# A change to a kernel

A Trainium2 kernel in raw Bass. Each change is traced through the code before it is run; then its result is given, and at the end why.

## The inputs

From the reference program:

~~~python
kernel_name = 'mk_seq_preln_d1_jaxref_r2_728c2d'
_drawn_inputs = setup_inputs
def setup_inputs(seed: int=0):
    np.random.seed(seed)
    _w = jnp.asarray
    def _L0_attn_setup():
        import jax, jax.numpy as jnp
        import numpy as np
        FP32_EPS = 1.1920929e-07
        def rms_norm(x):
            return x * jax.lax.rsqrt(jnp.mean(x * x, axis=-1, keepdims=True) + FP32_EPS)
        key = jax.random.key(seed)
        k1, k2, k3, k4 = jax.random.split(key, 4)
        n_embd, n_qkv = (512, 512)
        B, T = (4, 4096)
        def casted_init(k, out_f, in_f):
            s = 3.0 ** 0.5 * in_f ** (-0.5)
            return jax.random.uniform(k, (out_f, in_f), jnp.float32, -s, s)
        return {'x': jax.random.normal(k1, (B, T, n_embd), jnp.float32), 'w_qkv': casted_init(k2, 3 * n_qkv, n_embd), 'w_swiglu': casted_init(k3, 2 * n_embd, n_qkv), 'w_out': casted_init(k4, n_embd, n_embd)}
    _L0_attn_in = _L0_attn_setup()
    def _L0_ffn_setup():
        import jax, jax.numpy as jnp
        import numpy as np
        E = 8
        K = 2
        B, S, H = (4, 1024, 512)
        key = jax.random.key(seed)
        k1, k2, k3 = jax.random.split(key, 3)
        hidden_states = jax.random.normal(k1, (B, S, H), dtype=jnp.float32)
        weight = jax.random.normal(k2, (E, H, H), dtype=jnp.float32) * 0.02
        bias = jnp.zeros((E, H), dtype=jnp.float32)
        router_weight = jax.random.normal(k3, (E, H), dtype=jnp.float32) * 0.01
        router_bias = jnp.zeros((E,), dtype=jnp.float32)
        return {'hidden_states': hidden_states, 'weight': weight, 'bias': bias, 'router_weight': router_weight, 'router_bias': router_bias}
    _L0_ffn_in = _L0_ffn_setup()
    _d = {'L0_attn_x': _L0_attn_in['x'], 'L0_attn_w_qkv': _L0_attn_in['w_qkv'], 'L0_attn_w_swiglu': _L0_attn_in['w_swiglu'], 'L0_attn_w_out': _L0_attn_in['w_out'], 'L0_ffn_weight': _L0_ffn_in['weight'], 'L0_ffn_bias': _L0_ffn_in['bias'], 'L0_ffn_router_weight': _L0_ffn_in['router_weight'], 'L0_ffn_router_bias': _L0_ffn_in['router_bias']}
    _x0 = _d['L0_attn_x']
    _d['L0_attn_x'] = jax.random.normal(jax.random.fold_in(jax.random.key(seed), 1), (8, 1024, 512), dtype=_x0.dtype)
    del _x0
    return _d
def setup_inputs(seed=0):
    import zlib
    import numpy as np
    out = dict(_drawn_inputs(seed))
    spreads = {'L0_ffn_bias': (0.0, 0.1), 'L0_ffn_router_bias': (0.0, 0.1)}
    factors = {'L0_attn_w_qkv': 2.906}
    for name, (base, spread) in spreads.items():
        noise = np.random.default_rng([zlib.crc32(name.encode()), seed]).standard_normal(out[name].shape)
        drawn = base * np.exp(spread * noise) if base else spread * noise
        out[name] = jnp.asarray(drawn.astype(out[name].dtype))
    for name, factor in factors.items():
        out[name] = (out[name] * factor).astype(out[name].dtype)
    return out
~~~

## The kernel

This version passes the check below. Parts that the changes do not touch are left out, as marked.

~~~python
import numpy as np
import concourse.bass as bass
from concourse import mybir
from contextlib import ExitStack
T = 64
H = 512
E = 8
NP = E * (E - 1) // 2
# ... lines 9 to 15 stand in the diff
LN_EPS = 1e-05
RMS_EPS = 1.1920929e-07
# ... lines 18 to 22 left out
def build_program(nc, x, wq, wk, wv, wu, wg, wo, wm, bm, wr, br, consts, out):
    f32, f32r = mybir.dt.float32, mybir.dt.float32r
    bf16, u32, i32 = mybir.dt.bfloat16, mybir.dt.uint32, mybir.dt.int32
    ALU = mybir.AluOpType
    ACT = mybir.ActivationFunctionType
    AX = mybir.AxisListType
# ... lines 29 to 35 stand in the diff
    xd = x.rearrange("b (t p) h -> (b t) p h", p=128)
    od = out.rearrange("b s h -> (b s) h")
    wmv = wm.rearrange("e (k p) n -> e p k n", p=128)
# ... lines 39 to 46 stand in the diff
    with ctx:
        def sb(name, shape, dt=f32):
            return ctx.enter_context(nc.sbuf_tensor(name, shape, dt))
# ... lines 50 to 53 left out
        B = sb("B", [128, 28 * 512 + 32])
        def blk(n, m=1):
            at = n * 512 + (32 if n >= 18 else 0)
            return B[:, at:at + m * 512]
# ... lines 58 to 62 left out
        X1R = [B[:, 16 * 512 + n * ROW:16 * 512 + (n + 1) * ROW] for n in range(2)]
        X1 = [b_[:, 0:512] for b_ in X1R]
        X2 = [blk(18), blk(19)]
        ST = [blk(20, 4), blk(24, 4)]
# ... lines 67 to 82 stand in the diff
            return F[:, n * 512:(n + 1) * 512], Ff[:, n * 512:(n + 1) * 512]
        def w3(slot, part, k, lo=0, n=512):
            at = slot * 4096 + part * 2048 + k * 512 + lo
            return R[:, at:at + n]
        ident = sb("ident", [128, 128])
        one = sb("one", [128, 1])
        ones = one[:, 0:1].broadcast_to([128, 128])
# ... lines 90 to 97 left out
        tok = sb("tok", [128, T], i32)
# ... lines 99 to 102 left out
        qnum = sb("qnum", [128, NP])
# ... lines 104 to 122 left out
        rtmp = sb("rtmp", [128, 4 * E * BLK])
# ... lines 124 to 128 left out
        tkn, runq, newq = [sb(n, [128, NP]) for n in ("tkn", "runq", "newq")]
        early = sb("early", [128, 2 + NP])
# ... lines 131 to 150 left out
        dpbs = sem("d_pbs")
        dscat = [sem(f"d_scat{n}") for n in range(2)]
        did = [sem(f"d_id{n}") for n in range(2)]
        dwb = [sem(f"d_wb{n}") for n in range(8)]
        dg = [sem(f"d_g{n}") for n in range(NXG)]
# ... lines 156 to 159 left out
        def HS(u):
            at = 6 * 4096 + (u % 4) * 1024
# ... lines 162 to 170 stand in the diff
                    e.wait_ge(s["xs"], i - 2)
                    e.wait_ge(s["xx"], i - 2)
# ... lines 173 to 178 left out
            def store(i):
                e.wait_ge(s["x1"], i + 1)
                e.wait_ge(s["x2n"], i + 1)
                e.dma_start(x1v[i], X1R[i % 2]).then_inc(dx1st[i % 2], 16)
            def pair_bias_load():
                e.wait_ge(s["wlo"], 6)
                for a in range(E - 1):
                    n = E - 1 - a
                    e.dma_start(SU[0][FIRST[a]:FIRST[a] + n, :],
                                bm[a:a + 1, :].broadcast_to([n, H])).then_inc(dpbl, 16)
# ... lines 189 to 195 stand in the diff
                    if a:
                        e.wait_ge(s["ua"], u)
# ... lines 198 to 201 left out
            def unit_store(u):
                a, b, k = UNITS[u]
                e.wait_ge(s["ul"], u + 1)
                at = 6 * 4096 + (u % 4) * 1024
                e.dma_start(pwd[u // 4].rearrange("p (s k n) -> p s k n", s=2, k=4)[:, :, k, :],
                            Rf[:, at:at + 1024].rearrange("p (s n) -> p s n", s=2)).then_inc(dust[u % 4], 16)
            def load_pair(t):
                if t == 0:
                    for u in range(NU - 4, NU):
                        e.wait_ge(dust[u % 4], nth(u, 4))
                    e.wait_ge(dpbs, 16)
                if 2 <= t < 8:
                    e.wait_ge(s[("Km", "Vm", "Qm", "Gm", "Um", "Om")[t - 2]], T)
                if t >= 8:
# ... lines 216 to 229 stand in the diff
            load_w(0)
            load_w(1)
# ... lines 232 to 238 left out
            for o, i_ in ((trib[:, :], consts["tri"]), (oneb[:, :], consts["oneb"]), (revf[:, :], consts["rev"]),
                          (seg[:, :], consts["seg"]), (tok[:, :], consts["tok"]), (q80[:, :], consts["q80"]),
                          (qrow[:, :], consts["qrow"]), (qnum[:, :], consts["qnum"]), (jcol[:, :], consts["jcol"]),
# ... lines 242 to 272 left out
        def pool_program(p):
# ... lines 274 to 299 left out
            def yl(i):
# ... lines 301 to 303 left out
                p.tensor_tensor(fr(3)[0], DD, fr(2)[1], ALU.subtract).then_inc(s["yl"], 1)
            def x2n(i):
# ... lines 306 to 312 left out
                p.tensor_scalar(X2[i % 2], X1[i % 2], nm2[:, r:r + 1], X1R[i % 2][:, 512:513],
                                ALU.add, ALU.mult).then_inc(s["x2n"], 1)
            def pair_bias():
                p.wait_ge(dpbl, 16 * 2 * (E - 1))
                p.tensor_tensor(SU[0][0:NP, :], SU[0][0:NP, :], SU[1][0:NP, :], ALU.add).then_inc(s["pb"], 1)
            def unit_add(u):
# ... lines 319 to 322 left out
                if u == 0:
                    p.wait_ge(dpbs, 16)
                if u >= 2:
                    p.wait_ge(s["ul"], u - 1)
                p.tensor_tensor(SU[u % 2], UA[:, k * 512:(k + 1) * 512], UB[u % 2], ALU.add).then_inc(s["ua"], 1)
            def unit_lo(u):
                hi, lo = HS(u)
                p.wait_ge(s["uh"], u + 1)
                p.tensor_tensor(lo, SU[u % 2], hi.bitcast(f32), ALU.subtract).then_inc(s["ul"], 1)
            def place(t):
                if t % BLK == 0:
                    p.wait_ge(s["rt"], placed[t // BLK])
                if t == 0:
# ... lines 336 to 345 stand in the diff
                                     bass.IndirectOffsetOnAxis(ap=rowi[0:nj, 0:1], axis=0)).then_inc(did[late], 16)
# ... lines 347 to 363 stand in the diff
                p.wait_ge(s["ya"], J + 1)
                p.indirect_dma_start(od, bass.IndirectOffsetOnAxis(ap=idx[:, J:J + 1], axis=0), YO[J % 3], None,
                                     bounds_check=T * 128 - 1, oob_is_err=False).then_inc(dout[J % 3], 16)
# ... lines 367 to 369 left out
            sent = 0
            for i in range(T):
                rms(i, 0)
                if i:
                    yl(i - 1)
                rms(i, 1)
                if i + 2 < T:
# ... lines 377 to 380 left out
                    pair_bias()
                for u in units(i - 1):
# ... lines 383 to 415 stand in the diff
                a.wait_ge(dw[c], 16)
                a.activation(R[:, c * 4096:c * 4096 + 2048], home[c], ACT.Copy).then_inc(s["whi"], 1)
            def unit_hi(u):
                hi, lo = HS(u)
# ... lines 420 to 422 left out
                a.activation(hi, SU[u % 2], ACT.Copy).then_inc(s["uh"], 1)
            def xh(i):
                a.wait_ge(s["XT"], i + 1)
                if i:
                    a.wait_ge(s["Qm"], i)
                a.activation(fr(0)[0], pX[:, :], ACT.Copy).then_inc(s["xh"], 1)
            def sq(i, j):
                r = i % NSR
                a.wait_ge(s["Km" if j == 0 else "Qm"], i + 1)
                if i >= NSR:
                    a.wait_ge(s[f"ra{j}"], i - NSR + 1)
                if i >= 2:
                    a.wait_ge(s["s1"], i - 1)
# ... lines 436 to 458 left out
            def yh(i):
                a.wait_ge(s["y"], i + 1)
                if i:
                    a.wait_ge(s["Um"], i)
                a.activation(fr(2)[0], DD, ACT.Copy).then_inc(s["yh"], 1)
            def th(i):
                a.wait_ge(s["Gm"], i + 1)
                if i:
                    a.wait_ge(s["s1"], i)
# ... lines 468 to 484 left out
            def gh(J):
                a.wait_ge(s["GT"], J + 1)
# ... lines 487 to 493 stand in the diff
                if J == 0:
                    a.wait_ge(s["ul"], NU)
                elif J == 1:
                    a.wait_ge(s["s1"], T)
                else:
                    a.wait_ge(s["GT"], J - 1)
                a.activation(XN[J % 2], XG[J % NXG][:, 0:512], ACT.Identity, scale=XG[J % NXG][:, 512:513],
                             bias=XG[J % NXG][:, 513:514]).then_inc(s["xn"], 1)
# ... lines 502 to 505 left out
            for i in range(T):
# ... lines 507 to 528 left out
                    split_hi(3)
                if i == 1:
# ... lines 531 to 545 stand in the diff
            x2t(Z)
            gh(2)
            lt(Z)
            for J in range(3, NJ):
                if J == EARLY:
                    a.wait_ge(s["rt"], tab_done[1])
                if J == 3:
                    xn(J)
                gh(J)
                if J + 1 < NJ:
                    xn(J + 1)
        def vector_program(v):
            def stat(i):
                r = i % NSR
                v.wait_ge(dx[i % 3], nth(i, 3))
                if i >= NSR:
                    v.wait_ge(s["xx"], i - NSR + 1)
# ... lines 563 to 566 left out
                v.tensor_scalar(nm[:, r:r + 1], mv[:, r, 0:1], -1.0, None, ALU.mult)
                v.tensor_scalar(pa[:, r, 0:1], mv[:, r, 1:2], LN_EPS, None, ALU.add)
                v.tensor_scalar(pa[:, r, 1:2], mv[:, r, 1:2], Q1, Q0, ALU.mult, ALU.add).then_inc(s["stat"], 1)
            def split_lo(c):
                v.wait_ge(s["whi"], c + 1)
                v.tensor_tensor(R[:, c * 4096 + 2048:c * 4096 + 4096], home[c],
                                Rf[:, c * 4096:c * 4096 + 2048], ALU.subtract).then_inc(s["wlo"], 1)
            def xl(i):
                v.wait_ge(s["xh"], i + 1)
                if i:
                    v.wait_ge(s["Qm"], i)
                v.tensor_tensor(fr(1)[0], pX[:, :], fr(0)[1], ALU.subtract).then_inc(s["xl"], 1)
            def kv(i):
# ... lines 580 to 583 left out
                v.tensor_tensor(KVT, WT, pV[:, :], ALU.mult).then_inc(s["kv"], 1)
# ... lines 585 to 623 left out
            def x1(i):
# ... lines 625 to 638 left out
            def x2l(i):
                v.wait_ge(s["x2t"], i + 1)
                v.tensor_tensor(fr(7)[0], pH[:, :], fr(6)[1], ALU.subtract).then_inc(s["x2l"], 1)
            def lg(i):
                v.wait_ge(s["LTT"], i + 1)
                if i + 4 in RM_I:
                    v.wait_ge(s["RM"], RM_I.index(i + 4) + 1)
                if i + 4 == TT_I:
                    v.wait_ge(s["TT"], 1)
                if i + 4 == IT_I:
                    v.wait_ge(s["IT"], 1)
                v.tensor_reduce(L[:, :, i % (2 * BLK)], pX[:, 256:256 + 2 * E].rearrange("p (s e) -> p e s", e=E),
                                AX.X, ALU.add).then_inc(s["lg"], 1)
            def gl(J):
                v.wait_ge(s["gh"], J + 1)
                v.tensor_tensor(fr(2 * (J % 2) + 1)[0], TA[J % 2][:, :], fr(2 * (J % 2))[1],
                                ALU.subtract).then_inc(s["gl"], 1)
            def xb(J):
                if J == 0:
                    v.wait_ge(s["rt"], tab_done[0])
                if J == EARLY:
                    v.wait_ge(s["rt"], tab_done[1])
                at = v.value_load(tw[0:1, J:J + 1], min_val=0, max_val=7) * 512
                v.wait_ge(dwb[J % 8], 2 * nth(J, 8))
                v.wait_ge(s["xn"], J + 1)
                x1_ = XG[J % NXG][:, 0:512]
                v.tensor_tensor(x1_, x1_, B[:, bass.ds(at, 512)], ALU.add).then_inc(s["xb"], 1)
            def ya(J):
                v.wait_ge(s["MM"], J + 1)
                v.wait_ge(s["xb"], J + 1)
                if J >= 3:
                    v.wait_ge(dout[J % 3], nth(J - 3, 3))
                else:
                    v.wait_ge(s[("den", "y", "HT")[J]], T)
                v.tensor_tensor(YO[J % 3], YB[J % 3][:, :], XG[J % NXG][:, 0:512], ALU.add).then_inc(s["ya"], 1)
            done = [0]
            def ready():
                if done[0]:
                    v.wait_ge(s["rt"], done[0])
                done[0] += 1
            def route(b):
# ... lines 680 to 687 left out
                v.wait_ge(s["lg"], BLK * (b + 1))
                if b == 0:
                    v.wait_ge(dconst[1], 176)
                for Ls, M in ((LL, M1), (en(L2), t1)):
# ... lines 692 to 697 left out
                    v.tensor_reduce(mx, Ls.rearrange("p e t -> p t e"), AX.X, ALU.max).then_inc(s["rt"], 1)
# ... lines 699 to 704 left out
                    v.tensor_tensor(en(t1), en(t1), revb, ALU.mult).then_inc(s["rt"], 1)
                    yield
                    ready()
                    v.tensor_reduce(k1, en(t1).rearrange("p e t -> p t e"), AX.X, ALU.max).then_inc(s["rt"], 1)
# ... lines 709 to 714 left out
                v.tensor_tensor(m12[:, :], M1, t1, ALU.add).then_inc(s["rt"], 1)
                yield
                P3, M3 = en(PM[:, :]), en(m12[:, :])
                for c in range(E - 1):
                    ready()
                    w = E - 1 - c
                    v.tensor_tensor(P3[:, FIRST[c]:FIRST[c] + w, :], M3[:, c:c + 1, :].broadcast_to([128, w, n]),
                                    M3[:, c + 1:E, :], ALU.mult).then_inc(s["rt"], 1)
                    yield
                ready()
                v.tensor_tensor_scan(INC[:, :], seg[:, :], PM[:, :], 0.0, ALU.mult, ALU.add).then_inc(s["rt"], 1)
                yield "ranks"
                ready()
                v.wait_ge(s["RM"], b + 1)
# ... lines 729 to 735 stand in the diff
                ready()
                v.tensor_tensor(CAR[:, :], CAR[:, :], en(INC[:, :])[:, :, n - 1], ALU.add).then_inc(s["rt"], 1)
                yield
                row = rtmp[:, NP * n:NP * n + n]
                ready()
                v.tensor_reduce(row, en(at).rearrange("p q t -> p t q"), AX.X, ALU.add).then_inc(s["rt"], 1)
                yield
                ready()
                v.tensor_copy(pot[:, b * n:(b + 1) * n], row).then_inc(s["rt"], 1)
                yield
            def table(late):
                f, end, beg, c, ge, gb, hold = [rtmp[:, k * 32:k * 32 + NP] for k in range(7)]
                col, sl, fl = [rtmp[:, 224 + k:225 + k] for k in range(3)]
                c3 = rtmp[:, 228:231]
# ... lines 750 to 760 stand in the diff
                yield
                ready()
                v.tensor_scalar(f, f, MAGIC, MAGIC, ALU.add, ALU.subtract).then_inc(s["rt"], 1)
                yield
                if late:
                    ready()
                    v.tensor_tensor(f, f, tkn[:, :], ALU.subtract).then_inc(s["rt"], 1)
                    yield
                    ready()
                    v.tensor_scalar(f, f, 1.0, None, ALU.max).then_inc(s["rt"], 1)
                    yield
                    ready()
                    v.tensor_reduce(col, f, AX.X, ALU.add).then_inc(s["rt"], 1)
                    yield
                    ready()
                    v.tensor_scalar(col, col, -1.0, float(LATE), ALU.mult, ALU.add).then_inc(s["rt"], 1)
                    yield
                    ready()
                    v.tensor_scalar(c, qnum[:, :], col, None, ALU.is_lt).then_inc(s["rt"], 1)
                    yield
                    ready()
                    v.tensor_tensor(f, f, c, ALU.add).then_inc(s["rt"], 1)
                    yield
                    ready()
                    v.tensor_tensor(ge, f, ise, ALU.mult).then_inc(s["rt"], 1)
                    yield
                    ready()
                    v.tensor_tensor(gb, f, ge, ALU.subtract).then_inc(s["rt"], 1)
                    yield
                    ready()
                    v.tensor_tensor_scan(c, ones[:, 0:NP], ge, 0.0, ALU.mult, ALU.add).then_inc(s["rt"], 1)
                    yield
                    ready()
                    v.tensor_tensor_scan(end, ones[:, 0:NP], gb, c[:, NP - 1:NP], ALU.mult, ALU.add).then_inc(s["rt"], 1)
                    yield
                    ready()
                    v.tensor_tensor(c, c, end, ALU.subtract).then_inc(s["rt"], 1)
                    yield
                    ready()
                    v.tensor_tensor(c, c, ise, ALU.mult).then_inc(s["rt"], 1)
                    yield
                    ready()
                    v.tensor_tensor(end, end, c, ALU.add).then_inc(s["rt"], 1)
# ... lines 804 to 806 left out
                    v.tensor_tensor_scan(end, ones[:, 0:NP], f, 0.0, ALU.mult, ALU.add).then_inc(s["rt"], 1)
                    yield
                ready()
                v.tensor_tensor(beg, end, f, ALU.subtract).then_inc(s["rt"], 1)
# ... lines 811 to 813 left out
                    v.tensor_tensor(c, tkn[:, :], beg, ALU.subtract).then_inc(s["rt"], 1)
                    yield
                    ready()
                    v.tensor_tensor(q4[:, 0, :], c, qrow[:, :], ALU.add).then_inc(s["rt"], 1)
# ... lines 818 to 820 left out
                    v.tensor_scalar(c, beg, -1.0, float(EARLY), ALU.mult, ALU.add).then_inc(s["rt"], 1)
# ... lines 822 to 827 left out
                    v.tensor_scalar(ise, tkn[:, :], 0.0, None, ALU.is_gt).then_inc(s["rt"], 1)
                    yield
                    ready()
                    v.tensor_tensor_scan(cume, ones[:, 0:NP], ise, 0.0, ALU.mult, ALU.add).then_inc(s["rt"], 1)
                    yield
                    ready()
                    v.tensor_copy(nrun, cume[:, NP - 1:NP]).then_inc(s["rt"], 1)
                    yield
                    ready()
                    v.tensor_scalar(runq[:, :], cume, 5.0, None, ALU.add).then_inc(s["rt"], 1)
                    yield
                    ready()
                    v.tensor_copy(newq[:, :], ise).then_inc(s["rt"], 1)
                    yield
                    ready()
                    v.tensor_tensor(q4[:, 0, :], qrow[:, :], beg, ALU.subtract).then_inc(s["rt"], 1)
                    yield
                ready()
                v.tensor_copy(q4[:, 1, :], qnum[:, :]).then_inc(s["rt"], 1)
                yield
                ready()
                v.tensor_copy(q4[:, 2, :], runq[:, :]).then_inc(s["rt"], 1)
                yield
                ready()
                v.tensor_scalar(ge, end, jcol[:, 0:1], None, ALU.is_le).then_inc(s["rt"], 1)
                yield
                ready()
                v.tensor_scalar(gb, beg, jcol[:, 0:1], None, ALU.is_le).then_inc(s["rt"], 1)
                yield
                ready()
                v.tensor_tensor(gb, gb, ge, ALU.subtract).then_inc(s["rt"], 1)
                yield
                ready()
                v.tensor_tensor(o4, q4, gb.unsqueeze(1).broadcast_to([128, 3, NP]), ALU.mult).then_inc(s["rt"], 1)
                yield
                ready()
                v.tensor_reduce(c3, o4, AX.X, ALU.add).then_inc(s["rt"], 1)
                yield
                ready()
                v.tensor_tensor(rowi[:, :], c3[:, 0:1], jcol[:, :], ALU.add).then_inc(s["rt"], 1)
# ... lines 868 to 873 left out
                v.tensor_reduce(fl, ge, AX.X, ALU.add).then_inc(s["rt"], 1)
                yield
                ready()
                v.tensor_scalar(sl, c3[:, 2:3], 0.125, 1.0 / 16 - 0.5, ALU.mult, ALU.add).then_inc(s["rt"], 1)
                yield
                ready()
                v.tensor_scalar(sl, sl, MAGIC, MAGIC, ALU.add, ALU.subtract).then_inc(s["rt"], 1)
                yield
                ready()
                v.scalar_tensor_tensor(out=sl, in0=sl, scalar=-8.0, in1=c3[:, 2:3],
                                       op0=ALU.mult, op1=ALU.add).then_inc(s["rt"], 1)
                yield
                ready()
                v.scalar_tensor_tensor(out=col, in0=c3[:, 1:2], scalar=16.0, in1=sl,
                                       op0=ALU.mult, op1=ALU.add).then_inc(s["rt"], 1)
                yield
                ready()
                v.scalar_tensor_tensor(out=col, in0=fl, scalar=8.0, in1=col,
                                       op0=ALU.mult, op1=ALU.add).then_inc(s["rt"], 1)
                yield "rows"
                ready()
                v.wait_ge(s["TT"], 1 + late)
                v.tensor_copy(tc[:, now], pX[0:1, 288:288 + nj]).then_inc(s["rt"], 1)
                yield
                ready()
                v.tensor_copy(tw[:, now], pX[0:1, 384:384 + nj]).then_inc(s["rt"], 1)
                yield "table"
                ready()
                v.wait_ge(did[late], 16)
                v.tensor_copy(idf[0:nj, :], idi[0:nj, :]).then_inc(s["rt"], 1)
                yield "ids"
                ready()
                v.wait_ge(s["IT"], 1 + late)
                v.tensor_copy(idx[:, now], pX[:, 288:288 + nj]).then_inc(s["rt"], 1)
# ... lines 908 to 920 stand in the diff
                    yield
                    ready()
# ... lines 923 to 941 stand in the diff
                yield from table(1)
# ... lines 943 to 948 stand in the diff
            v.memset(one[:, :], 1.0).then_inc(s["setup"], 1)
            v.memset(zt, T * 128).then_inc(s["setup"], 1)
# ... lines 951 to 957 left out
            v.memset(X1R[0][:, 514:ROW], 0.0)
            v.memset(X1R[1][:, 514:ROW], 0.0)
            routing = [iter(())]
            held = [False]
            def side(m=1):
                for _ in range(m):
                    if not held[0] and next(routing[0], None) in ("ranks", "rows", "table", "ids"):
                        held[0] = True
            for i in range(T):
# ... lines 967 to 973 stand in the diff
                    y_chain(i - 1)
                    side(m)
# ... lines 976 to 978 left out
                if i >= 2:
                    hl(i - 2)
                    if i == IT_I:
                        held[0] = False
                    side(m)
                if i + 2 < T:
# ... lines 985 to 997 left out
                if i >= 4:
# ... lines 999 to 1002 left out
                    if i in (TT_I, IT_I):
                        held[0] = False
                        side(2)
                    side(m)
                if i:
                    hc(i - 1)
                    side(m)
                if i == 0:
                    split_lo(3)
                if i == 1:
                    v.wait_ge(s["wrh"], 1)
                    v.tensor_tensor(wrr[:, :, E:2 * E], wrs[:, :, :], wrf[:, :, 0:E],
# ... lines 1015 to 1045 stand in the diff
        def tensor_program(pe):
            def transposes(dst, src):
# ... lines 1048 to 1050 left out
            def token_mm(bank, slot, hi, lo):
                for k in range(4):
                    th, tl = hi[:, k * 128:(k + 1) * 128], lo[:, k * 128:(k + 1) * 128]
                    pe.matmul(bank[:, :], th, w3(slot, 0, k), start=(k == 0), stop=False)
                    pe.matmul(bank[:, :], th, w3(slot, 1, k), start=False, stop=False)
                    ins = pe.matmul(bank[:, :], tl, w3(slot, 0, k), start=False, stop=(k == 3))
                return ins
            def pe_x(i):
# ... lines 1059 to 1067 left out
                transposes(pX, XS).then_inc(s["XT"], 1)
            def qkv(i):
                pe.wait_ge(s["xl"], i + 1)
                for label, bank, slot, war in (("Km", pK, 0, "scw"), ("Vm", pV, 1, "sckv"), ("Qm", pQ, 2, "den")):
                    if i == 0:
                        pe.wait_ge(s["wlo"], slot + 1)
                    else:
                        pe.wait_ge(s[war], i)
                    token_mm(bank, slot, fr(0)[0], fr(1)[0]).then_inc(s[label], 1)
            def tr(i):
                pe.wait_ge(s["expk"], i + 1)
                transposes(pK, WT).then_inc(s["TW"], 1)
                pe.wait_ge(s["kv"], i + 1)
                transposes(pV, KVT).then_inc(s["TKV"], 1)
                pe.wait_ge(s["expq"], i + 1)
# ... lines 1083 to 1088 stand in the diff
                    pe.wait_ge(s["wlo"], 4)
                token_mm(pG, 3, fr(2)[0], fr(3)[0]).then_inc(s["Gm"], 1)
            def um(i):
# ... lines 1092 to 1095 left out
                token_mm(pU, 4, fr(2)[0], fr(3)[0]).then_inc(s["Um"], 1)
# ... lines 1097 to 1103 left out
            def om(i):
                pe.wait_ge(s["hl"], i + 1)
                if i:
                    pe.wait_ge(s["x1"], i)
# ... lines 1108 to 1116 left out
            def pe_lg(i):
# ... lines 1118 to 1123 left out
                if i + 3 in RM_I:
                    pe.wait_ge(s["rt"], ranks_read[RM_I.index(i + 3)])
# ... lines 1126 to 1138 left out
            def ranks(b):
                n = BLK
                rk = pX[:, 288:288 + NP * n]
# ... lines 1142 to 1148 stand in the diff
                pe.matmul(rk, trib[:, :], PM[:, :], start=True, stop=False)
                pe.matmul(rk, oneb[:, :], CAR[:, :].unsqueeze(2).broadcast_to([128, NP, n]), start=False, stop=False)
                pe.matmul(rk, oneb[:, :], q80[:, :].unsqueeze(2).broadcast_to([128, NP, n]), start=False, stop=False)
                pe.matmul(rk, oneb[:, :], INC[:, :], start=False, stop=True).then_inc(s["RM"], 1)
            def rows(late):
                nj = LATE if late else EARLY
                pe.wait_ge(s["rt"], rows_made[late])
                pe.transpose(pX[0:1, 288:288 + nj], rtmp[0:nj, 224:225], ident[0:nj, 0:nj])
                pe.transpose(pX[0:1, 384:384 + nj], rtmp[0:nj, 225:226], ident[0:nj, 0:nj]).then_inc(s["TT"], 1)
            def ids(late):
                nj = LATE if late else EARLY
                pe.wait_ge(s["rt"], ids_made[late] - 1)
                pe.transpose(pX[:, 288:288 + nj], idf[0:nj, :], ident[0:nj, 0:nj]).then_inc(s["IT"], 1)
            def gt(J):
# ... lines 1163 to 1170 stand in the diff
                    pe.wait_ge(s["rt"], tab_done[0])
                if J == EARLY:
                    pe.wait_ge(s["rt"], tab_done[1])
                at = pe.value_load(tw[0:1, J:J + 1], min_val=0, max_val=7) * 4096
                hi, lo = fr(2 * (J % 2))[0], fr(2 * (J % 2) + 1)[0]
                bank = YB[J % 3]
                pe.wait_ge(dwb[J % 8], 2 * nth(J, 8))
                if J < 3:
                    pe.wait_ge(s[("scw", "sckv", "den")[J]], T)
                else:
                    pe.wait_ge(s["ya"], J - 2)
                pe.wait_ge(s["gl"], J + 1)
                for k in range(4):
                    wh = R[:, bass.ds(at + k * 512, 512)]
                    pe.matmul(bank[:, :], hi[:, k * 128:(k + 1) * 128], wh, start=(k == 0), stop=False)
                    pe.matmul(bank[:, :], lo[:, k * 128:(k + 1) * 128], wh, start=False, stop=False)
                    wl = R[:, bass.ds(at + (2048 + k * 512), 512)]
                    ins = pe.matmul(bank[:, :], hi[:, k * 128:(k + 1) * 128], wl, start=False, stop=(k == 3))
                ins.then_inc(s["MM"], 1)
            pe_x(0)
            for i in range(T):
# ... lines 1192 to 1204 left out
                if i in RM_I:
                    ranks(RM_I.index(i))
                if i == TT_I:
                    rows(0)
                if i == IT_I:
                    ids(0)
                if i:
                    um(i - 1)
                if i >= 3:
# ... lines 1214 to 1242 stand in the diff
                if J == TT_J:
# ... lines 1244 to 1253 stand in the diff
        block = ctx.enter_context(nc.Block())
        @block.sync
        def _(e):
            sync_program(e)
        @block.gpsimd
        def _(e):
            pool_program(e)
        @block.scalar
        def _(e):
            scalar_program(e)
        @block.vector
        def _(e):
            vector_program(e)
        @block.tensor
        def _(e):
            tensor_program(e)
# ... lines 1270 to 1276 stand in the diff
        arrays[name] = a
        aps[name] = nc.dram_tensor(name, a.shape, mybir.dt.from_np(a.dtype), kind="ExternalInput").ap()
# ... lines 1279 to 1283 left out
    q = np.arange(NP, dtype=np.float32)
    seg = np.ones((128, NP, BLK), np.float32)
    seg[:, :, 0] = 0
    consts = {
# ... lines 1288 to 1295 left out
        "qnum": give("c_qnum", np.tile(q, (128, 1))),
# ... lines 1297 to 1310 left out
~~~

## The check

Each version is built for the chip and then run in the instruction-level simulator with its race detector on. The run must end, and the outputs must be finite and agree with the reference within bounds. A version can fail by a data race, a semaphore race, a deadlock, NaN or inf, wrong values, a read of memory that it has not written, or a refusal by the build. The simulator fills memory that was never written with NaN and refuses most reads of bytes that still belong to an earlier tile. The race detector takes semaphore waits and drains, with what follows from them, as order. Queue order serves between TensorE's matmuls and transposes, except in the row-tile case below; on another engine it does not order a compute instruction's write after an earlier compute instruction's read, whatever the distance. It also counts as data races, when nothing orders them, two engines on one PSUM bank and 32-partition quadrant, reads included; two matmuls from different row tiles of one tiling mode into one bank and quadrant; and two Pool instructions in which different Q7 cores both read or both write the same 16 partitions, the cores being counted from each operand's start partition. A wait on an engine's compute instruction covers its earlier compute instructions. Most reads of SBUF or PSUM bytes last written under another tensor's name are refused, padding included.

## Change 1, to the kernel above

~~~diff
--- before.py
+++ after.py
@@ -9,7 +9,7 @@
 PAIRS = [(a, b) for a in range(E) for b in range(a + 1, E)]
 FIRST = [0] + [sum(E - 1 - c for c in range(a + 1)) for a in range(E - 1)]
 BLK = 8
-EARLY = 20
+EARLY = 18
 LATE = T + NP - 1 - EARLY
 STRIDE = 10240
 ROW = 528
@@ -29,7 +29,8 @@
     NB = T // BLK
     NJ = EARLY + LATE
     Z = T - 1
-    EB = NB - 2
+    EB = NB - 3
+    ET = BLK * (EB + 1)
     UNITS = [(a, b, k) for a, b in PAIRS for k in range(4)]
     NU = len(UNITS)
     U0 = 4
@@ -39,8 +40,8 @@
     slots = [wk, wv, wq, wg, wu, wo]
     x1d = nc.dram_tensor("x1_scratch", [T * 128, ROW], f32).ap()
     x1v = x1d.rearrange("(t p) h -> t p h", p=128)
-    pwd = nc.dram_tensor("pair_weights", [NP, 128, 4096], f32).ap()
-    pbd = nc.dram_tensor("pair_biases", [NP, H], f32).ap()
+    pwd = nc.dram_tensor("pair_weights", [NP + 1, 128, 4096], f32).ap()
+    pbd = nc.dram_tensor("pair_biases", [NP + 1, H], f32).ap()
     ixd = nc.dram_tensor("token_scratch", [NP * STRIDE, 1], i32).ap()
     ixr = ixd.rearrange("(r c) o -> r (c o)", c=128)
     ctx = ExitStack()
@@ -67,16 +68,16 @@
         UA = blk(20, 4)
         UB = [blk(24), blk(25)]
         SU = [blk(26), blk(27)]
-        NXG = 5
-        at0 = 20 * 512 + 32
-        XG = [B[:, at0 + n * ROW:at0 + (n + 1) * ROW] for n in range(NXG)]
-        at0 += NXG * ROW
-        idx = B[:, at0:at0 + NJ].bitcast(u32)
-        at0 = 27 * 512 + 32
-        tc, tw = [B[0:1, at0 + n * NJ:at0 + (n + 1) * NJ].bitcast(i32) for n in range(2)]
-        at0 += 2 * NJ
-        idi = B[0:LATE, at0:at0 + 128].bitcast(i32)
-        idf = B[0:LATE, at0 + 128:at0 + 256]
+        tab = sb("tab", [128, 3 * NJ + 256])
+        idx = tab[:, 0:NJ].bitcast(u32)
+        tc, tw = [tab[0:1, (1 + n) * NJ:(2 + n) * NJ].bitcast(i32) for n in range(2)]
+        idi = tab[0:LATE, 3 * NJ:3 * NJ + 128].bitcast(i32)
+        idf = tab[0:LATE, 3 * NJ + 128:3 * NJ + 256]
+        XGA = sb("XGA", [128, 2 * ROW])
+        XG = [XGA[:, n * ROW:(n + 1) * ROW] for n in range(2)]
+        XG += [B[:, 20 * 512 + 32 + n * ROW:20 * 512 + 32 + (n + 1) * ROW] for n in range(5)]
+        XG += [B[:, 12 * 512 + n * ROW:12 * 512 + (n + 1) * ROW] for n in range(3)]
+        NXG = len(XG)
         XN = [blk(26), TH_]
         YO = [CW, CKV, S1]
         def fr(n):
@@ -162,9 +163,11 @@
             return R[:, at:at + 512], R[:, at + 512:at + 1024]
         def units(i):
             return [u for u in (2 * (i - U0), 2 * (i - U0) + 1) if 0 <= u < NU]
-        RM_I = [BLK * b + BLK - 1 + 7 for b in range(NB - 2)] + [BLK * EB + BLK - 1 + 6]
-        TT_I, IT_I = Z - 1, Z
-        RM_J, TT_J, IT_J = 5, 9, 11
+        RM_I = [BLK * b + BLK - 1 + 7 for b in range(NB - 1)]
+        RM_I[EB] -= 1
+        TT_I, IT_I = RM_I[EB] + 3, RM_I[EB] + 4
+        RM_J, TT_J, IT_J = 4, 8, 10
+        NEAR = IT_J + 2
         def sync_program(e):
             def load_x(i):
                 if i >= 3:
@@ -189,7 +192,7 @@
                     e.dma_start(SU[1][FIRST[a]:FIRST[a] + n, :], bm[a + 1:E, :]).then_inc(dpbl, 16)
             def pair_bias_store():
                 e.wait_ge(s["pb"], 1)
-                e.dma_start(pbd, SU[0][0:NP, :]).then_inc(dpbs, 16)
+                e.dma_start(pbd[0:NP, :], SU[0][0:NP, :]).then_inc(dpbs, 16)
             def unit_load(u):
                 a, b, k = UNITS[u]
                 if k == 0 and b == a + 1:
@@ -216,14 +219,14 @@
                     e.wait_ge(s["MM"], t - 7)
                     e.wait_ge(s["xb"], t - 7)
                 code = e.value_load(tc[0:1, t:t + 1], min_val=0, max_val=NP * 16 - 1)
-                slot, new, pair = code % 8, (code // 8) % 2, code // 16
+                slot, new, pair = code & 7, (code >> 3) & 1, code >> 4
                 e.dma_start(Rf[:, bass.ds(slot * 4096, 4096)],
                             pwd[bass.ds(pair, 1), :, :].rearrange("o p n -> p (o n)"),
                             cond=new, max_dma_last_dim=2048).then_inc(dwb[t % 8], 16)
                 if t < 8:
-                    for name in (("TQ",), ("yl",), ("xx",), (), (), ("XT",), ("kv", "TW"), ("TKV",))[t]:
+                    for name in (("xx",), (), (), ("XT",), ("kv", "TW"), ("TKV",), ("TQ",), ("yl",))[t]:
                         e.wait_ge(s[name], T)
-                e.dma_start(B[:, bass.ds(slot * 512, 512)], pbd[bass.ds(pair, 1), :].broadcast_to([128, H]),
+                e.dma_start(B[:, bass.ds(((slot + 2) & 7) * 512, 512)], pbd[bass.ds(pair, 1), :].broadcast_to([128, H]),
                             cond=new).then_inc(dwb[t % 8], 16)
             load_x(0)
             e.dma_start(ident[:, :], consts["ident"]).then_inc(dconst[0], 16)
@@ -336,10 +339,10 @@
                     p.wait_ge(dix0, 80)
                     p.wait_ge(dconst[1], 176)
                 p.indirect_dma_start(ixd, bass.IndirectOffsetOnAxis(ap=pot[:, t:t + 1], axis=0),
-                                     tok[:, t:t + 1], None).then_inc(dscat[t // (BLK * (EB + 1))], 16)
+                                     tok[:, t:t + 1], None).then_inc(dscat[t // (ET)], 16)
             def read_ids(late):
-                lo, nj = (BLK * (EB + 1), LATE) if late else (0, EARLY)
-                hi = T if late else BLK * (EB + 1)
+                lo, nj = (ET, LATE) if late else (0, EARLY)
+                hi = T if late else ET
                 p.wait_ge(dscat[late], 16 * (hi - lo))
                 p.wait_ge(s["rt"], rows_made[late])
                 p.indirect_dma_start(idi[0:nj, :], None, ixr,
@@ -347,17 +350,19 @@
             def gather(J):
                 if J == 0:
                     p.wait_ge(s["rt"], ids_made[0])
-                    for t in (BLK * (EB + 1) - 2, BLK * (EB + 1) - 1):
+                    for t in (ET - 2, ET - 1):
                         p.wait_ge(dx1st[t % 2], nth(t, 2))
+                if J == 2:
                     p.wait_ge(s["ua"], NU)
-                    p.wait_ge(s["ul"], NU)
+                if J == 7:
+                    p.wait_ge(s["x1"], T)
                 if J == EARLY:
                     p.wait_ge(s["rt"], ids_made[1])
                     for t in (T - 2, T - 1):
                         p.wait_ge(dx1st[t % 2], nth(t, 2))
                 if J >= NXG:
                     p.wait_ge(s["ya"], J - NXG + 1)
-                have = T * 128 if J >= EARLY else 128 * BLK * (EB + 1)
+                have = 128 * (T if J >= EARLY else ET)
                 p.indirect_dma_start(XG[J % NXG], None, x1d[0:have, :], bass.IndirectOffsetOnAxis(ap=idx[:, J:J + 1], axis=0),
                                      bounds_check=have - 1, oob_is_err=False).then_inc(dg[J % NXG], 16)
             def scatter(J):
@@ -383,33 +388,39 @@
                     unit_lo(u)
                 for u in units(i):
                     unit_add(u)
-                for b in range(EB + 1):
+                for b in range(NB - 1):
                     if i > RM_I[b]:
-                        for _ in range(8 if b == EB else 4):
+                        for _ in range(4):
                             if sent < BLK * (b + 1):
                                 place(sent)
                                 sent += 1
                 if i == TT_I:
                     read_ids(0)
-            for J in range(NXG - 1):
+                if i == Z - 1:
+                    gather(0)
+                    gather(1)
+            for J in range(2, 5):
                 gather(J)
             yl(Z)
             x2n(Z - 1)
             x2n(Z)
-            asked = NJ
+            while sent < BLK * (NB - 1):
+                place(sent)
+                sent += 1
+            asked_ids, asked = False, 5
             for J in range(1, NJ):
                 scatter(J - 1)
-                if J > RM_J:
-                    for _ in range(2):
-                        if sent < T:
-                            place(sent)
-                            sent += 1
-                            if sent == T:
-                                asked = J
-                if J == asked + 1:
+                for _ in range(3):
+                    if sent < T and J > RM_J:
+                        place(sent)
+                        sent += 1
+                if sent == T and J > TT_J and not asked_ids:
                     read_ids(1)
-                if J + NXG - 2 < NJ:
-                    gather(J + NXG - 2)
+                    asked_ids = True
+                for _ in range(2):
+                    if asked < min(J + NXG, EARLY if J < NEAR else NJ):
+                        gather(asked)
+                        asked += 1
             scatter(NJ - 1)
         def scalar_program(a):
             def split_hi(c):
@@ -487,7 +498,7 @@
                 if J >= 2:
                     a.wait_ge(s["MM"], J - 1)
                 else:
-                    a.wait_ge(s["Um"], T)
+                    a.wait_ge(s["Um" if J else "Qm"], T)
                 a.activation(fr(2 * (J % 2))[0], TA[J % 2][:, :], ACT.Copy).then_inc(s["gh"], 1)
             def xn(J):
                 a.wait_ge(dg[J % NXG], nth(J, NXG))
@@ -531,15 +542,16 @@
                     a.wait_ge(dconst[1], 176)
                     a.activation(wrr[:, :, 0:E], wrs[:, :, :], ACT.Copy).then_inc(s["wrh"], 1)
             hh(Z - 1)
+            a.wait_ge(s["rt"], tab_done[0])
+            xn(0)
             x2t(Z - 2)
+            gh(0)
             yh(Z)
             th(Z)
             lt(Z - 2)
             hh(Z)
-            a.wait_ge(s["rt"], tab_done[0])
-            for J in (0, 1):
-                xn(J)
-                gh(J)
+            xn(1)
+            gh(1)
             x2t(Z - 1)
             lt(Z - 1)
             xn(2)
@@ -729,7 +741,7 @@
                 at = rtmp[:, 0:NP * n]
                 v.tensor_tensor(at, pX[:, 288:288 + NP * n], PM[:, :], ALU.mult).then_inc(s["rt"], 1)
                 yield
-                if b >= EB:
+                if b in (EB, NB - 1):
                     ready()
                     v.tensor_copy(cnt[:, :], pX[:, 160:160 + NP]).then_inc(s["rt"], 1)
                     yield
@@ -750,11 +762,9 @@
                 q4 = PM[:, 0:6 * NP].bitcast(f32).rearrange("p (a q) -> p a q", a=3)
                 o4 = INC[:, 0:6 * NP].bitcast(f32).rearrange("p (a q) -> p a q", a=3)
                 ise, cume = early[:, 2:2 + NP], hold
-                nrun, big = early[:, 0:1], early[:, 1:2]
+                nrun, res, gone = early[:, 0:1], early[:, 1:2], rtmp[:, 231:232]
                 j0, nj = (EARLY, LATE) if late else (0, EARLY)
                 now = slice(j0, j0 + nj)
-                if not late:
-                    v.wait_ge(s["ul"], NU)
                 ready()
                 v.tensor_scalar(f, cnt[:, :], 1.0 / 128, (127.0 / 128 if late else 0.0) - HALF,
                                 ALU.mult, ALU.add).then_inc(s["rt"], 1)
@@ -908,13 +918,22 @@
                 yield
                 if not late:
                     ready()
-                    v.tensor_scalar(big, nrun, 8.5, None, ALU.is_ge).then_inc(s["rt"], 1)
-                    yield
-                    ready()
-                    v.tensor_scalar(c, qnum[:, :], 1.0, nrun, ALU.add, ALU.add).then_inc(s["rt"], 1)
-                    yield
-                    ready()
-                    v.tensor_tensor(c, c, cume, ALU.subtract).then_inc(s["rt"], 1)
+                    v.tensor_scalar(res, nrun, 8.0, None, ALU.min).then_inc(s["rt"], 1)
+                    yield
+                    ready()
+                    v.tensor_tensor(gone, nrun, res, ALU.subtract).then_inc(s["rt"], 1)
+                    yield
+                    ready()
+                    v.tensor_scalar(c, cume, gone, None, ALU.is_gt).then_inc(s["rt"], 1)
+                    yield
+                    ready()
+                    v.tensor_tensor(ise, ise, c, ALU.mult).then_inc(s["rt"], 1)
+                    yield
+                    ready()
+                    v.tensor_scalar(newq[:, :], ise, -1.0, 1.0, ALU.mult, ALU.add).then_inc(s["rt"], 1)
+                    yield
+                    ready()
+                    v.tensor_tensor_scan(c, ones[:, 0:NP], newq[:, :], nrun, ALU.mult, ALU.add).then_inc(s["rt"], 1)
                     yield
                     ready()
                     v.tensor_tensor(ge, cume, c, ALU.subtract).then_inc(s["rt"], 1)
@@ -923,19 +942,8 @@
                     v.tensor_tensor(ge, ge, ise, ALU.mult).then_inc(s["rt"], 1)
                     yield
                     ready()
-                    v.tensor_tensor(c, c, ge, ALU.add).then_inc(s["rt"], 1)
-                    yield
-                    ready()
-                    v.tensor_tensor(col, nrun, big, ALU.mult).then_inc(s["rt"], 1)
-                    yield
-                    ready()
-                    v.tensor_scalar(runq[:, :], c, col, 5.0, ALU.add, ALU.add).then_inc(s["rt"], 1)
-                    yield
-                    ready()
-                    v.tensor_scalar(c, ise, -1.0, 1.0, ALU.mult, ALU.add).then_inc(s["rt"], 1)
-                    yield
-                    ready()
-                    v.tensor_scalar(newq[:, :], c, big, None, ALU.max).then_inc(s["rt"], 1)
+                    v.scalar_tensor_tensor(out=runq[:, :], in0=ge, scalar=5.0, in1=c,
+                                           op0=ALU.add, op1=ALU.add).then_inc(s["rt"], 1)
                     yield
             def last_block():
                 yield from route(NB - 1)
@@ -943,6 +951,8 @@
             def early_block():
                 yield from route(EB)
                 yield from table(0)
+            def next_block():
+                yield from route(EB + 1)
             v.memset(brc[:, :], 0.0).then_inc(s["setup"], 1)
             v.memset(mh[:, :], -0.5).then_inc(s["setup"], 1)
             v.memset(CAR[:, :], 0.0).then_inc(s["setup"], 1)
@@ -967,7 +977,9 @@
                 for b in range(EB + 1):
                     if i == BLK * b + BLK - 1 + 5:
                         routing[0] = early_block() if b == EB else route(b)
-                m = 1 if i < RM_I[EB] - 1 else 2 if i < RM_I[EB] else 4
+                if i == ET + BLK - 1 + 5:
+                    routing[0] = next_block()
+                m = 2 if RM_I[EB] - 1 <= i <= IT_I + 1 else 1
                 if i:
                     scan(i - 1)
                     side(m)
@@ -1015,31 +1027,32 @@
                                     ALU.subtract).then_inc(s["wrl"], 1)
             scan(Z)
             hl(Z - 1)
+            gl(0)
             y_chain(Z)
             x2l(Z - 2)
             lg(Z - 3)
             x1(Z - 1)
             hc(Z)
-            side(4)
             lg(Z - 2)
             hl(Z)
-            gl(0)
             gl(1)
+            xb(0)
+            ya(0)
             x2l(Z - 1)
             x1(Z)
-            for J in range(NJ):
-                if J == 0:
+            for J in range(1, NJ):
+                if J == 1:
                     x2l(Z)
                     lg(Z - 1)
-                if 1 < J + 1 < NJ:
+                if J + 1 < NJ:
                     gl(J + 1)
-                if J == 2:
+                if J == 3:
                     lg(Z)
                     routing[0] = last_block()
                     held[0] = False
                 if J in (RM_J + 1, TT_J + 1, IT_J, IT_J + 1):
                     held[0] = False
-                side(10)
+                side(12)
                 xb(J)
                 ya(J)
             assert done[0] == ids_made[1], (done[0], ids_made)
@@ -1083,6 +1096,8 @@
                 transposes(pQ, EQT).then_inc(s["TQ"], 1)
             def gm(i):
                 pe.wait_ge(s["yl"], i + 1)
+                if i == Z:
+                    pe.wait_ge(s["gl"], 1)
                 if i:
                     pe.wait_ge(s["s1"], i)
                 else:
@@ -1142,7 +1157,7 @@
                 pe.wait_ge(s["rt"], marks_made[b])
                 if b == NB - 1:
                     pe.wait_ge(s["lg"], T)
-                if b >= EB:
+                if b in (EB, NB - 1):
                     pe.matmul(pX[:, 160:160 + NP], oneb[:, :], CAR[:, :], start=True, stop=False)
                     pe.matmul(pX[:, 160:160 + NP], oneb[:, :],
                               INC[:, :].rearrange("p (q t) -> p q t", t=n)[:, :, n - 1], start=False, stop=True)
@@ -1163,8 +1178,10 @@
                 pe.wait_ge(s["xn"], J + 1)
                 if J >= 2:
                     pe.wait_ge(s["gl"], J - 1)
+                elif J == 1:
+                    pe.wait_ge(s["h"], T)
                 else:
-                    pe.wait_ge(s["h"], T)
+                    pe.wait_ge(s["s1"], Z)
                 transposes(TA[J % 2], XN[J % 2]).then_inc(s["GT"], 1)
             def mm(J):
                 if J == 0:
@@ -1214,29 +1231,30 @@
                     pe_lg(i - 3)
                 tr(i)
             pe_h(Z - 1)
+            gt(0)
             om(Z - 1)
             pe_r(Z - 2)
             pe_lt(Z - 3)
+            mm(0)
             gm(Z)
             pe_lg(Z - 2)
             um(Z)
             pe_lt(Z - 2)
             pe_h(Z)
-            gt(0)
             gt(1)
             om(Z)
             pe_r(Z - 1)
             pe_lg(Z - 1)
-            for J in range(NJ):
-                if 1 < J + 1 < NJ:
+            for J in range(1, NJ):
+                if J + 1 < NJ:
                     gt(J + 1)
                 mm(J)
-                if J == 0:
+                if J == 1:
                     pe_r(Z)
                     pe_lt(Z - 1)
-                if J == 1:
+                if J == 2:
                     pe_lg(Z)
-                if J == 2:
+                if J == 3:
                     pe_lt(Z)
                 if J == RM_J:
                     ranks(NB - 1)
@@ -1244,10 +1262,10 @@
                     rows(1)
                 if J == IT_J:
                     ids(1)
-        base = [24 * b for b in range(NB - 1)] + [24 * (NB - 2) + 25 + 41]
+        base = [24 * b for b in range(EB + 1)] + [24 * EB + 25 + 40, 24 * EB + 25 + 40 + 24]
         marks_made = [n + 20 for n in base]
-        ranks_read = [n + (22 if b >= EB else 21) for b, n in enumerate(base)]
-        placed = [n + (25 if b >= EB else 24) for b, n in enumerate(base)]
+        ranks_read = [n + (22 if b in (EB, NB - 1) else 21) for b, n in enumerate(base)]
+        placed = [n + (25 if b in (EB, NB - 1) else 24) for b, n in enumerate(base)]
         rows_made = [placed[EB] + 27, placed[NB - 1] + 33]
         tab_done = [rows_made[0] + 2, rows_made[1] + 2]
         ids_made = [placed[EB] + 31, placed[NB - 1] + 37]
@@ -1270,7 +1288,7 @@
 def kernel(**inputs):
     import concourse.bacc as bacc
     from concourse.bass_utils import run_bass_kernel_spmd
-    nc = bacc.Bacc("TRN2", target_bir_lowering=False, num_devices=1)
+    nc = bacc.Bacc("TRN2", target_bir_lowering=False, num_devices=1, dynamic_dma_scratch_size=8192)
     arrays, aps = {}, {}
     def give(name, a):
         a = np.ascontiguousarray(a)
~~~

### Trace

1. The hunks in order.
- `EARLY` goes 20 → 18. Then `LATE` = 64+28-1-18 = 73 and `NJ` = 91.
- `EB = NB - 3` = 5, `ET` = 48. `pwd` and `pbd` gain one row.
- `idx`, `tc`, `tw`, `idi`, `idf` move to a new `tab`. `XG` becomes 10 buffers: 2 in the new `XGA`, 5 from block 20 of `B`, 3 from block 12.
- `RM_I`, `TT_I`, `IT_I`, `RM_J`, `TT_J`, `IT_J` change and `NEAR` is new.
- `pair_bias_store` writes rows 0:NP.
- `load_pair` decodes with shifts. Its bias goes to block `(slot + 2) & 7` and its wait list is rotated.
- Pool: scatter, `read_ids` and `gather` counts, with gathers earlier.
- Scalar: `gh(0)` waits on Qm, and the tail is reordered.
- Vector: count copy for two blocks, new run numbering, `next_block`, a new `m`, and a reordered tail.
- PE: `gm(Z)` waits on gl, `gt(0)` waits on s1 ≥ Z, and the tail is reordered.
- The `base` tables change and the DMA scratch becomes 8192.

2. `rt` counts. The early tail after the `idx` copy was 10 increments: big, c, c, ge, ge, c, col, runq, c, newq. It is now 9: res, gone, c, ise, newq, scan, ge, ge, runq. The constant goes 41 → 40, which matches. `base[5]` = 120, `base[6]` = 120+25+40 = 185 and `base[7]` = 209. `route(6)` has no count copy, so it adds 24. The `b in (EB, NB - 1)` tests agree in vector, PE and `placed`.

3. New operands. `gone` is `rtmp[:, 231:232]`. `rtmp` has 4·8·8 = 256 columns, `c3` ends at 231 and `hold` at 220, so nothing overlaps. `gone` is written one step before it is read as a [P,1] scalar, with `ready()` between them.

4. Placement schedule. `RM_I` = [14, 22, 30, 38, 46, 53, 62], `TT_I` = 56, `IT_I` = 57. After 40 earlier sends, Pool sends 4 at i=54 and 4 at i=55. That is 48, so `read_ids(0)` at 56 waits for 16·48 on `dscat[0]`. Tiles 48..63 use `dscat[1]`, and `read_ids(1)` waits 16·16. `next_block` starts at i=60, two trips before `ranks(6)` at 62, the same spacing as blocks 0..4. The early generator must finish by then. After IT at 57 it has 10 steps left, with m=2 through 58, which suffices. The waits guarding `pX` after `rows(0)` and `ids(0)` are partly in left-out lines.

5. Gather buffers. `XG[2..6]` span B columns 10272..12912, below block 26 at 13344. They cover UA, UB and no SU, and `p.wait_ge(s["ua"], NU)` at J==2 closes their last readers. `XG[7..9]` span 6144..7728, below X1R at 8192. Their earlier owner is in left-out lines, and the guard is `x1` ≥ T. `XGA` and `tab` are fresh. Gather 0 needs tokens below 6144, and the dx1st waits for 46 and 47 cover them.

6. Space. `tab` is (273+256)·4 = 2116 B and `XGA` is 4224 B, so 6340 B more, against 8192 B released from the scratch. The full sum cannot be formed, but the balance is favourable.

7. Bias destination: which block does each first load use? `runq` for the first run is cume 1 + 5 = 6, because spare weight slots 6 and 7 come first. Runs 0, 1, 2, … take slots 6, 7, 0, 1, …. The old bias blocks were 6, 7, 0, 1, …, with waits TQ, yl, xx, …. The new blocks are 0, 1, 2, 3, …, and the rotated list puts xx at t=0, XT at t=3 and yl at t=7. The writer side is consistent with its own waits.

8. Who reads those biases? `xb` has `at = v.value_load(tw[0:1, J:J + 1], ...) * 512` and then `B[:, bass.ds(at, 512)]`. No hunk touches it. `tw` is copied from the transpose of `rtmp[..., 225]`, which is `sl`, the weight slot in 0..7. PE uses the same number as `* 4096` into R, so `tw` cannot also carry the shifted bias block.
- J=0: slot 6, bias written to block 0, `xb(0)` reads block 6.
- J=1: bias in block 1, `xb(1)` reads block 7.
- J=2: bias in block 2, `xb(2)` reads block 0, holding run 0's bias.
The added bias therefore belongs to another run or to old attention data. The biases have spread 0.1, so the result would also be wrong.

9. Is the misplaced read ordered against later bias loads? Run r reads block (r+6)%8, which run r+6 writes next. With distinct runs, load t=7 writes block 7. It waits `Om` ≥ T and `yl` ≥ T, neither of which follows from `xb(1)`. Its `dwb[7]` has nothing to do with that reader. Load t=8 writes block 0 after `MM` ≥ 1 and `xb` ≥ 1, so only `xb(0)` is covered. `xb(2)` reads block 0 with no edge to it. In a middle trip, t=14 writes block 6 after `xb` ≥ 7, that is `xb(6)`, while `xb(8)` reads slot 6's block, unordered. The old mapping left eight runs between reuses, which the `t - 7` wait covered. The new reader has only six.

10. Could `cond=new` hide that? A repeated pair delays run r+6. The hazard remains while that run starts at t ≤ J+7 for the last reader J. At about 219 early tokens per pair, most quotas are one tile, some zero or two, so such windows should exist among the 18 early tiles. `xb(0)` against t=6 depends on left-out sync lines, since store(Z) may precede that load. The t=7 and t=8 cases do not.

11. PE tail. `gt(0)` writes a TA bank after s1 ≥ Z, and `gm(Z)` waits gl ≥ 1. That keeps the early transpose apart from the last G product if TA[0] is pG. The bank names are left out. `mm(0)` waits scw ≥ T for its bank.

12. Weighing. The count tables, placement and buffers close as far as printed. The bias write moved two blocks while `xb` still indexes by weight slot. Wrong values are certain, but they are compared only at the end. Along the way, bias DMAs land in blocks that later `xb` reads touch, with no ordering semaphore. The forecast is a data race reported first, with wrong values as the alternative if repeated pairs separate every such access.

Verdict before the run: it fails with a data race (chance of passing: 4 in 100).

### Result

The version deadlocked.

~~~text
DeadlockException: Deadlock detected!
simulate(): machine quiescent with 6 timeline(s) still parked — deadlock:
  Core 0: ACT waits for PE, PE waits for ACT.
  Core 0: ACT is stuck at I-12116 (EventSemaphore, just before kernel.py:495): s_LG (Sem166) is 63 and must be >= 64. PE I-28106 (Matmult, kernel.py:1146) would add 1, but comes 37 instructions after I-28019, where PE is stuck.
  Core 0: PE is stuck at I-28019 (EventSemaphore, just before kernel.py:1062): s_xn (Sem137) is 3 and must be >= 4. ACT I-12120 (Activation, kernel.py:511) would add 1, but comes 3 instructions after I-12116, where ACT is stuck; 87 more instructions would add to it.
  Core 0: SP is stuck at I-1506 (EventSemaphore, just before kernel.py:221): s_MM (Sem172) is 2 and must be >= 3. PE I-28095 (Matmult, kernel.py:1205) would add 1, but comes 28 instructions after I-28019, where PE is stuck; 88 more instructions would add to it.
  Core 0: PL is stuck at I-8761 (RegisterMove, just before kernel.py:370): s_ya (Sem123) is 2 and must be >= 3. DVE I-17139 (TensorTensor, kernel.py:685) would add 1, but comes 8 instructions after I-17117, where DVE is stuck; 88 more instructions would add to it.
  Core 0: DVE is stuck at I-17117 (TensorTensor, kernel.py:666): s_gh (Sem136) is 3 and must be >= 4. ACT I-12123 (Activation, kernel.py:502) would add 1, but comes 5 instructions after I-12116, where ACT is stuck; 87 more instructions would add to it.
~~~

## Trying a fix

ACT waits in `lt(Z)` for `s_LG` 64, which `pe_lg(Z)` gives; PE waits in `gt(3)` for `s_xn` 4. ACT issues `lt(Z)` before `xn(3)`. PE now issues `gt(3)` at the head of trip 2 and `pe_lg(Z)` at its end, so each holds the other. SP, Pool and DVE wait behind them. The shift of `pe_lg(Z)` from `J == 1` to `J == 2` set it off: formerly it preceded `gt(3)`. A repair must restore that order; moving it into trip 1 keeps `gt(2)`, `mm(1)` and `pe_lt(Z - 1)` before it and leaves ACT alone. Separately, step 8 holds: the bias load writes block `(slot + 2) & 7`, while `xb` reads block `slot`; `xb` must use the same shift.

~~~diff
--- before.py
+++ after.py
@@ -671,5 +671,5 @@
                 if J == EARLY:
                     v.wait_ge(s["rt"], tab_done[1])
-                at = v.value_load(tw[0:1, J:J + 1], min_val=0, max_val=7) * 512
+                at = ((v.value_load(tw[0:1, J:J + 1], min_val=0, max_val=7) + 2) & 7) * 512
                 v.wait_ge(dwb[J % 8], 2 * nth(J, 8))
                 v.wait_ge(s["xn"], J + 1)
@@ -1253,5 +1253,4 @@
                     pe_r(Z)
                     pe_lt(Z - 1)
-                if J == 2:
                     pe_lg(Z)
                 if J == 3:
~~~

With `pe_lg(Z)` before `gt(3)`, `lt(Z)` can finish, then `xn(3)`, `gt(3)`, `gh(3)` and `gl(3)` follow; the later trips close by the printed waits. `xb` then reads the block its own load filled, and the `t - 7` wait covers reuse eight runs later. Left-out waits in `pe_lg` are the main doubt, though the same tiles precede it as before. The late table and late gathers have not yet run and could hide another fault. Passing is more likely than not. Chance of passing: 77 in 100.

The patched version passed the check.

The run confirms that the patched order ends, with no race reported and right values; it was not run on a chip. Neither hunk was tested alone. The patch cures the wait and mends the bias read. It gives up putting `gt(3)` and `mm(2)` ahead of `pe_lg(Z)`. The sentence above that a repair must restore that order is too strict: by the printed waits, issuing `xn(3)` before `lt(Z)` on ACT would also break the cycle. That `lt` holds the `LG` wait rests on left-out lines, as does its increment in `pe_lg`.

## Why change 1 failed

The deciding rule shows in the messages: each engine reaches its waits in program order, so a producer placed behind a wait on its own engine cannot help to satisfy that wait. Before the change, trip J=1 on PE ran `gt(2)`, `mm(1)`, `pe_lg(Z)`, and that order protected the ACT lines.

For the bias, reader and writer must derive the block from the slot by one formula. A chip would hang too: the Trainium skill's page on debugging hangs names unsatisfiable semaphore waits as a cause.

The trace in hindsight. Step 11 fell short. It stopped the PE tail at `gt(0)`, `gm(Z)` and `mm(0)`, and no step ran the `range(1, NJ)` loop against the ACT tail. Step 1 had noted both reorderings. Writing out the first two PE trips beside `lt(Z)` and `if J == 3: xn(J)` would have shown the cycle.

Step 8 found a second fault in the code, which the patched version mends. No run reached a comparison of values with the bare slot still in `xb`.

Steps 9 and 10 inferred a race, and step 12 ranked it first without checking that the program gets that far. The failing run had finished `xb(1)` and SP was past load 7, yet no race was reported, so it does not confirm that pair. `xb(2)`, the reader in step 9's other early pair, lay beyond the deadlock.

To carry over. When a software-pipelined tail is reordered on any engine, write out every engine's tail in order. Check that each producer moved behind a wait (`pe_lg(Z)` behind `gt(3)`) is not itself needed, directly or through other engines, before the instruction that satisfies that wait.
